# A change to a kernel

A Trainium2 kernel in raw Bass. Each change is traced through the code before it is run; then its result is given, and at the end why.

## The inputs

From the reference program:

~~~python
kernel_name = 'mk_conv_preact_d2_conv_nchw512_r2_31fa46'
~~~

The reference program's inputs, by name, type and shape:

~~~text
x: float32 [8, 256, 32, 32]
L0_conv_w_sta: float32 [128, 256, 1, 1]
L0_conv_b_sta: float32 [128]
L0_conv_w_cv1: float32 [256, 512, 1, 1]
L0_conv_b_cv1: float32 [256]
L0_conv_w_cv2: float32 [256, 512, 1, 1]
L0_conv_b_cv2: float32 [256]
L0_conv_w_cvend: float32 [256, 512, 1, 1]
L0_conv_b_cvend: float32 [256]
L0_conv_w_dwh: float32 [512, 1, 1, 3]
L0_conv_b_dwh: float32 [512]
L0_conv_w_dwv: float32 [512, 1, 3, 1]
L0_conv_b_dwv: float32 [512]
L0_conv_w_ddwh: float32 [512, 1, 1, 3]
L0_conv_b_ddwh: float32 [512]
L0_conv_w_ddwv: float32 [512, 1, 3, 1]
L0_conv_b_ddwv: float32 [512]
L0_conv_w_c1: float32 [512, 512, 1, 1]
L0_conv_b_c1: float32 [512]
L1_conv_w1: float32 [256, 256]
L1_conv_w2: float32 [256, 256]
~~~

## The kernel

This version passes the check below. Parts that the changes do not touch are left out, as marked.

~~~python
import concourse.bass as bass
from concourse import mybir
from contextlib import ExitStack
F32 = mybir.dt.float32
F32R = mybir.dt.float32r
ALU = mybir.AluOpType
ACT = mybir.ActivationFunctionType
AX = mybir.AxisListType.X
RMAX = bass.bass_isa.ReduceOp.max
P = 128
B = 8
C = 256
CT = C // P
H = W = 32
N = H * W
HALF = 512
C4 = 512
KT = C4 // P
LEVELS = 3
WP = W + 4
GROUP = C // 32
T_POOL = 0.9
K2 = 25
LOWEST = -3.4028235e38
STAGES = 4
# ... lines 26 to 30 left out
    def __init__(self, sem, per, credit=0):
        self.sem, self.per, self.credit = sem, per, credit
    def at(self, image, k):
        return image * self.per + k + self.credit
class Steps:
    def __init__(self, eng, counted, image, k=0):
        self.eng, self.counted, self.image, self.k = eng, counted, image, k
    def did(self, ins):
        self.k += 1
# ... lines 40 to 46 stand in the diff
    return ap.rearrange("p (h w) -> p h w", w=W)
class Chain:
    def __init__(self, ctx, nc):
        def sb(name, shape):
            return ctx.enter_context(nc.sbuf_tensor(name, shape, F32))
# ... lines 52 to 97 stand in the diff
        self.add(own, self.sum_b[:, :, :], sa[:, :, 0:W], sa[:, :, 2:W + 2])
        self.add(own, self.tall_sum[:, 2:H + 2], self.sum_b[:, :, :], self.zero[:, :, 4:WP])
        self.add(own, self.sum_rows(), self.tall_sum[:, 0:H + 2], self.tall_sum[:, 1:H + 3])
    def box_sums_end(self, pool, i, level):
        own = Steps(pool, self.summed, i, 6 * level + 4)
        sv = self.sum_rows()
        self.add(own, self.sum_b[:, :, :], sv[:, 0:H], sv[:, 2:H + 2])
        self.add(own, self.sum_b[:, :, :], self.sum_b[:, :, :], self.tall_sum[:, 4:H + 4])
    def add(self, own, out, in0, in1, first=False):
        if not first:
            own.wait()
# ... lines 109 to 144 stand in the diff
        self.nc, self.chain = nc, chain
        self.second = ctx.enter_context(nc.sbuf_tensor("pooled", [P, N], F32))
        self.shared = ctx.enter_context(nc.sbuf_tensor("q_all", [P, KT, N], F32R))
        self.other = None
        self.second_in = Signal(ctx.enter_context(nc.semaphore("pooled_second_in")), 16)
        self.others_in = Signal(ctx.enter_context(nc.semaphore("pooled_others_in")), 16)
        self.stored = [ctx.enter_context(nc.semaphore(f"stored{u}")) for u in range(2)]
        self.hi_done = Signal(ctx.enter_context(nc.semaphore("pooled_hi")), KT)
        self.lo_done = Signal(ctx.enter_context(nc.semaphore("pooled_lo")), KT)
        self.levels = levels.rearrange("(l b) p n -> b p l n", b=B)
# ... lines 155 to 162 left out
    def raw(self, k):
        if k == 0:
            return self.chain.inner(0)
# ... lines 166 to 173 stand in the diff
        wait(dve, self.hi_done, i, n + 1)
        self.nc.vector.tensor_tensor(image2d(self.lo(k)), self.raw(k), image2d(self.hi(k)).bitcast(F32),
                                     ALU.subtract).then_inc(self.lo_done.sem, 1)
def phase_a(nc, x, w, consts, keep, levels, rmc, box, chain, pooled):
    with ExitStack() as ctx:
        def sb(name, shape, dt=F32):
            return ctx.enter_context(nc.sbuf_tensor(name, shape, dt))
        def sem(name):
            return ctx.enter_context(nc.semaphore(name))
# ... lines 183 to 186 left out
        stem = (pooled.second, chain.work_b)
        raw, at = {}, 0
        space = x_all[:, 0:3].rearrange("p b t n -> p (b t n)")
        for k, (tiles, cols) in SPLIT.items():
# ... lines 191 to 193 left out
        mv = sb("mv", [P, B * CT, 2])
# ... lines 195 to 198 left out
        ps = ctx.enter_context(nc.psum_tensor("ps_a", [P, 2, N], F32))
# ... lines 200 to 207 left out
        var_done = sem("a_var_done")
# ... lines 209 to 214 stand in the diff
        stem_done = sem("a_stem_done")
        max_done = sem("a_max_done")
        box_ready = sem("a_box_ready")
        stored = pooled.stored
# ... lines 219 to 226 left out
        def _(sp):
# ... lines 228 to 234 left out
            def store(n, u):
                sp.wait_ge(stem_done, n + 3)
                sp.dma_start(levels[n], stem[u][:, :]).then_inc(stored[u], 16)
# ... lines 238 to 244 stand in the diff
        @block.scalar
        def _(act):
# ... lines 247 to 253 left out
            def silu(n, u):
# ... lines 255 to 257 left out
                nc.scalar.activation(stem[u][:, :], ps[:, u], ACT.Silu, bias=keep["b_sta"]).then_inc(stem_done, 1)
# ... lines 259 to 268 stand in the diff
                    silu(pair * 2 + u, u)
# ... lines 270 to 316 left out
        def _(dve):
# ... lines 318 to 372 left out
            dve.wait_ge(box_in, 16)
# ... lines 374 to 379 stand in the diff
            return ctx.enter_context(nc.sbuf_tensor(name, shape, dt))
        def sem(name):
            return ctx.enter_context(nc.semaphore("b_" + name))
# ... lines 383 to 385 left out
        e_hi = sb("e_hi", [P, 2, N], F32R)
        e_lo = sb("e_lo", [P, 2, N], F32R)
        ey_hi = sb("ey_hi", [P, 2, N], F32R)
        ey_lo = sb("ey_lo", [P, 2, N], F32R)
# ... lines 390 to 397 left out
        ps_e = ctx.enter_context(nc.psum_tensor("ps_e", [P, N], F32))
        ps_ey = ctx.enter_context(nc.psum_tensor("ps_ey", [P, N], F32))
        loaded = [sem(f"loaded{u}") for u in range(2)]
        turned = sem("turned")
        exp_done, e_hi_done, e_lo_done = sem("exp_done"), sem("e_hi_done"), sem("e_lo_done")
        ey_done, ey_hi_done, ey_lo_done = sem("ey_done"), sem("ey_hi_done"), sem("ey_lo_done")
        sum_e_done, sum_ey_done = sem("sum_e_done"), sem("sum_ey_done")
# ... lines 405 to 407 left out
        eps_set, gate = sem("eps_set"), sem("gate")
        stored = pooled.stored
        block = ctx.enter_context(nc.Block())
        def images(eng, head, step, tail, unroll_final=False):
# ... lines 412 to 457 left out
        def _(pe):
            def turn(q, u):
                n = q * 2 + u
                pe.wait_ge(loaded[u], q * 16 + 16)
                pe.wait_ge(ey_done, n + 1)
# ... lines 463 to 494 stand in the diff
            def step(level, q, h, u, m, behind, ahead, final):
# ... lines 496 to 504 left out
        def _(act):
# ... lines 506 to 529 left out
            def step(level, q, h, u, m, behind, ahead, final):
                estimate(q, u)
                if ahead == 2:
# ... lines 533 to 542 stand in the diff
        @block.gpsimd
# ... lines 544 to 570 left out
        def _(dve):
# ... lines 572 to 599 left out
            def step(level, q, h, u, m, behind, ahead, final):
# ... lines 601 to 606 left out
                if m == 0:
                    chain.column_maxima(dve, 0, level)
# ... lines 609 to 615 stand in the diff
                    maximum(q - 1, B // 2 - 1, 1)
# ... lines 617 to 624 left out
    keep = {k: ctx.enter_context(nc.sbuf_tensor("k_" + k, v, F32)) for k, v in shapes.items()}
    at = 0
    for k, n in COLUMNS.items():
        keep[k] = keep["columns"][:, at:at + n]
# ... lines 629 to 631 left out
    for k, (tiles, cols) in SPLIT.items():
        for part in ("_hi", "_lo"):
# ... lines 634 to 637 left out
    ident = np.eye(P, dtype=np.float32)
# ... lines 639 to 642 left out
def columns(inputs):
# ... lines 644 to 646 left out
    cols = [tiles(inputs["L0_conv_b_" + k]) for k in ("sta", "cv1", "cv2", "cvend", "c1")]
    names = ("dwh", "dwv", "ddwh", "ddwv")
    cols += [inputs["L0_conv_w_" + k].reshape(KT, P, 3).transpose(1, 0, 2).reshape(P, -1) for k in names]
    cols += [tiles(inputs["L0_conv_b_" + k]) for k in names]
# ... lines 651 to 658 stand in the diff
        def signal(name, per, credit=0):
            return Signal(ctx.enter_context(nc.semaphore("c_" + name)), per, credit)
# ... lines 661 to 665 left out
        pooled.other = f_all
# ... lines 667 to 669 left out
        q_hi, q_lo = q_all[:, 0:CT], q_all[:, CT:KT]
# ... lines 671 to 678 stand in the diff
        stats = sb("c_stats", [P, CT, 2, 6])
        mv = sb("c_mv", [P, CT, 2])
# ... lines 681 to 685 left out
        slots = [ctx.enter_context(nc.psum_tensor(f"slot{n}", [P, N], F32)) for n in range(3)]
        ps_o = ctx.enter_context(nc.psum_tensor("ps_o", [P, HALF], F32))
        ps_ot = ctx.enter_context(nc.psum_tensor("ps_ot", [P, HALF], F32))
        x_loaded = signal("x_loaded", 16)
        stored = signal("stored", 16)
        cv = signal("cv", 2 * CT)
        y_ready = signal("y_ready", KT)
        taps_centre = signal("taps_centre", KT * STAGES)
        taps = signal("taps", 2 * KT * STAGES)
        a_hi_done = signal("a_hi", KT)
        a_lo_done = signal("a_lo", KT)
        c1 = signal("c1", KT)
# ... lines 698 to 711 left out
        qv = signal("qv", 4)
        qv_hi = signal("qv_hi", 4)
        qv_lo = signal("qv_lo", 4)
        scores = signal("scores", TILES)
        maxed = signal("maxed", TILES)
        prob_done = signal("prob", TILES)
        turned = signal("turned", TILES, credit=TILES)
        pt_hi_done = signal("pt_hi", TILES)
        pt_lo_done = signal("pt_lo", TILES)
# ... lines 721 to 729 left out
        def steps(eng, step):
            step(0, True, False, True)
            with eng.Fori(1, B - 1) as i:
# ... lines 733 to 748 stand in the diff
            return [(0, 0), (0, 1), (1, 0), (0, 2), (1, 1), (0, 3), (1, 2), (2, 0),
# ... lines 750 to 758 stand in the diff
        def wait_before(eng, i, n, attn):
            c, s = schedule(attn)[n]
            if s:
                wait(eng, taps, i, finished(c, s - 1, attn))
            else:
# ... lines 764 to 782 stand in the diff
                    sp.dma_start(out_v[i - 1], x1[:, :, :]).then_inc(stored.sem, 16)
                    wait(sp, stored, i - 1, 16)
# ... lines 785 to 793 left out
        def _(pool):
            def inputs_lo(i, n):
# ... lines 796 to 804 stand in the diff
                    nc.gpsimd.tensor_tensor(rstd[:, :], spread[:, :], keep["minus_half"][:, 0:CT], ALU.pow).then_inc(rstd_done.sem, 1)
                if attn and conv:
# ... lines 807 to 826 stand in the diff
            def released(use, i, own):
# ... lines 828 to 850 stand in the diff
                            between()
                    last.then_inc(cv.sem, 1)
                def cols(m):
                    return slice(m * P, (m + 1) * P)
# ... lines 855 to 909 left out
                        last = nc.tensor.transpose(slot[:, cols(m)], prob[:, cols(m)], keep["ident"][:, :])
# ... lines 911 to 923 left out
                        last = nc.tensor.transpose(ps_ot[:, cols(d)], mixed[:, t % 2, cols(d)], keep["ident"][:, :])
# ... lines 925 to 933 left out
# ... lines 934 to 940 stand in the diff
# ... lines 941 to 944 left out
                if attn:
# ... lines 946 to 962 left out
                    for t in range(TILES):
# ... lines 964 to 967 left out
# ... lines 968 to 973 stand in the diff
                    if not conv:
# ... lines 975 to 987 stand in the diff
        def _(act):
            def step(i, conv, attn, chained):
# ... lines 990 to 993 left out
                    nc.scalar.activation(y[:, c], slots_of["cv", k][:, :], ACT.Silu, bias=bias).then_inc(y_ready.sem, 1)
                def centre_tap(n):
# ... lines 996 to 999 left out
                    nc.scalar.activation(dst, src, ACT.Identity, scale=keep["taps"][:, s, c, 1:2],
                                         bias=keep["b_taps"][:, s, c:c + 1]).then_inc(taps_centre.sem, 1)
                def exponent(t):
# ... lines 1003 to 1010 stand in the diff
                    wait(act, turned, i - 1, t + 1)
                    nc.scalar.copy(pt_hi[:, t % 2], slots_of["t", t][:, :]).then_inc(pt_hi_done.sem, 1)
# ... lines 1013 to 1015 left out
                def gated_hi(m):
                    wait(act, gated, i, m + 1)
                    nc.scalar.copy(y_hi[:, m], y[:, m]).then_inc(y_hi_done.sem, 1)
                def scale_mixed(t):
# ... lines 1020 to 1033 stand in the diff
                    for n in range(CT):
# ... lines 1035 to 1050 left out
                if attn:
                    for k in range(4):
# ... lines 1053 to 1056 left out
                        else:
                            nc.scalar.copy(v_all[:, k - 2], src).then_inc(qv_hi.sem, 1)
                        if k == 2:
# ... lines 1060 to 1068 stand in the diff
                    for t in range(TILES):
                        if t > 1:
                            scale_mixed(t - 2)
                        if t:
                            turned_hi(t - 1)
# ... lines 1074 to 1079 stand in the diff
                            centre_tap(BEFORE + t + 1)
# ... lines 1081 to 1085 left out
                        inputs_hi(2)
# ... lines 1087 to 1106 stand in the diff
                if conv:
                    for m in range(CT):
# ... lines 1109 to 1120 stand in the diff
            def step(i, conv, attn, chained):
                def outer_taps(n):
                    c, s, src, dst = stage(n, attn)
# ... lines 1124 to 1134 left out
                        nc.vector.scalar_tensor_tensor(o, u, keep["taps"][:, s, c, tap:tap + 1], o, ALU.mult, ALU.add).then_inc(taps.sem, 1)
                def turned_lo(t):
                    wait(dve, pt_hi_done, i - 1, t + 1)
                    nc.vector.tensor_tensor(pt_lo[:, t % 2], slots_of["t", t][:, :], pt_hi[:, t % 2].bitcast(F32),
                                            ALU.subtract).then_inc(pt_lo_done.sem, 1)
# ... lines 1140 to 1151 left out
                    nc.vector.scalar_tensor_tensor(y[:, m], slots_of["c1", m][:, :], keep["b_c1"][:, m:m + 1], y[:, m],
                                                   ALU.add, ALU.mult).then_inc(gated.sem, 1)
                def gated_lo(m):
                    wait(dve, y_hi_done, i, m + 1)
                    nc.vector.tensor_tensor(y_lo[:, m], y[:, m], y_hi[:, m].bitcast(F32), ALU.subtract).then_inc(y_lo_done.sem, 1)
                def add_l0(m):
                    wait(dve, x_loaded, i, 16)
                    wait(dve, ended, i, m + 1)
                    nc.vector.tensor_tensor(x1[:, m], a[:, m], x1[:, m], ALU.add).then_inc(added.sem, 1)
# ... lines 1161 to 1167 stand in the diff
                    wait(dve, group_mean, i - 1, 1)
                    small.did(nc.vector.tensor_tensor(dev[:, :], mv[:, :, 0], ps_o[:, 0:CT], ALU.subtract))
# ... lines 1170 to 1184 left out
                if not conv:
                    for t in range(CT):
                        wait(dve, f_hi_done, i - 1, t + 1)
                        nc.vector.tensor_tensor(f_lo[:, t], a[:, t], f_hi[:, t].bitcast(F32), ALU.subtract).then_inc(f_lo_done.sem, 1)
# ... lines 1189 to 1194 stand in the diff
                    for k in range(4):
# ... lines 1196 to 1208 left out
                    for t in range(TILES):
# ... lines 1210 to 1213 left out
                        if conv and t:
# ... lines 1215 to 1269 stand in the diff
                    dve.sem_inc(stats_gate, 1)
# ... lines 1271 to 1275 left out
def program(nc, x, w, consts, levels, out):
    with ExitStack() as ctx:
# ... lines 1278 to 1289 stand in the diff
    from concourse.bass_utils import run_bass_kernel_spmd
# ... lines 1291 to 1299 left out
    levels = nc.dram_tensor("levels", ((LEVELS + 1) * B, P, N), F32, kind="Internal").ap()
# ... lines 1301 to 1307 left out
~~~

## The check

Each version is built for the chip and then run in the instruction-level simulator with its race detector on. The run must end, and the outputs must be finite and agree with the reference within bounds. A version can fail by a data race, a semaphore race, a deadlock, NaN or inf, wrong values, a read of memory that it has not written, or a refusal by the build. The simulator fills memory that was never written with NaN and refuses most reads of bytes that still belong to an earlier tile.

## Change 1, to the kernel above

~~~diff
--- before.py
+++ after.py
@@ -40,7 +40,7 @@
         ins.then_inc(self.counted.sem, 1)
     def wait(self):
         self.eng.wait_ge(self.counted.sem, self.counted.at(self.image, self.k))
-MIX = 7
+MIX = 8
 def wait(eng, sig, image, k):
     eng.wait_ge(sig.sem, sig.at(image, k))
 def image2d(ap):
@@ -52,46 +52,54 @@
         def counted(name, per):
             return Signal(ctx.enter_context(nc.semaphore("chain_" + name)), per)
         self.nc = nc
-        self.stem = sb("chain_in", [P, N])
-        self.wide = sb("wide", [P, LEVELS + 1, H, WP])
+        self.wide = sb("wide", [P, LEVELS + 1, N])
+        self.pairs = sb("pairs", [P, H, WP])
+        self.tall = sb("tall", [P, H + 4, W])
+        self.work_a = sb("work_a", [P, (H + 2) * W])
+        self.work_b = sb("work_b", [P, N])
+        self.loaded = counted("loaded", 16)
+        self.zeroed = counted("zeroed", LEVELS)
+        self.done = counted("done", MIX * LEVELS)
+        self.summed = counted("summed", 6 * LEVELS)
+        self.turned = counted("turned", LEVELS)
+        self.hi_done = counted("hi", LEVELS)
+        self.lo_done = counted("lo", LEVELS)
+        self.boxed = counted("boxed", LEVELS)
+        self.borders = ctx.enter_context(nc.semaphore("chain_borders"))
+        self.gate = ctx.enter_context(nc.semaphore("chain_gate"))
+        self.n_borders = 2 + 2
+    def borrow(self, ctx):
+        def sb(name, shape):
+            return ctx.enter_context(self.nc.sbuf_tensor(name, shape, F32))
         self.zero = sb("zero", [P, H, WP])
-        self.tall = sb("tall", [P, H + 4, W])
         self.tall_sum = sb("tall_sum", [P, H + 4, W])
         self.sum_a = sb("sum_a", [P, (H + 2) * W])
         self.sum_b = sb("sum_b", [P, H, W])
-        self.work_a = sb("work_a", [P, (H + 2) * W])
-        self.work_b = sb("work_b", [P, N])
-        self.loaded = counted("loaded", 16)
-        self.padded = counted("padded", 1 + LEVELS)
-        self.done = counted("done", MIX * LEVELS)
-        self.summed = counted("summed", 6 * LEVELS)
-        self.averaged = counted("averaged", LEVELS)
-        self.borders = ctx.enter_context(nc.semaphore("chain_borders"))
-        self.gate = ctx.enter_context(nc.semaphore("chain_gate"))
-        self.n_borders = 2 + 2 * LEVELS + 1
     def inner(self, k):
-        return self.wide[:, k, :, 2:2 + W]
+        return image2d(self.wide[:, k])
     def set_sum_borders(self):
         self.nc.gpsimd.memset(self.zero[:, :, :], 0.0).then_inc(self.borders, 1)
         self.nc.gpsimd.memset(self.tall_sum[:, :, :], 0.0).then_inc(self.borders, 1)
     def set_max_borders(self):
-        for k in range(LEVELS):
-            self.nc.vector.memset(self.wide[:, k, :, 0:2], LOWEST).then_inc(self.borders, 1)
-            self.nc.vector.memset(self.wide[:, k, :, 2 + W:WP], LOWEST).then_inc(self.borders, 1)
+        self.nc.vector.memset(self.pairs[:, :, :], LOWEST).then_inc(self.borders, 1)
         self.nc.vector.memset(self.tall[:, :, :], LOWEST).then_inc(self.borders, 1)
-    def pad_first(self, act, i):
-        wait(act, self.loaded, i, 16)
-        self.nc.scalar.copy(self.inner(0), image2d(self.stem[:, :])).then_inc(self.padded.sem, 1)
-        self.nc.scalar.copy(self.zero[:, :, 2:2 + W], image2d(self.stem[:, :])).then_inc(self.padded.sem, 1)
-    def pad_next(self, act, i, level):
-        wait(act, self.done, i, MIX * level)
+    def zero_first(self, act):
+        wait(act, self.loaded, 0, 16)
+        self.zero_level(0)
+    def zero_next(self, act, level):
+        wait(act, self.done, 0, MIX * level)
         act.sem_inc(self.gate, 1)
-        self.nc.scalar.copy(self.zero[:, :, 2:2 + W], self.inner(level)).then_inc(self.padded.sem, 1)
-    def average(self, act, i, level):
-        wait(act, self.summed, i, 6 * (level + 1))
-        self.nc.scalar.mul(self.sum_b[:, :, :], self.sum_b[:, :, :], (1.0 - T_POOL) / K2).then_inc(self.averaged.sem, 1)
+        self.zero_level(level)
+    def zero_level(self, level):
+        self.nc.scalar.copy(self.zero[:, :, 2:2 + W], self.inner(level)).then_inc(self.zeroed.sem, 1)
+    def turned_hi(self, act, i, level, slot, hi):
+        wait(act, self.turned, i, level + 1)
+        self.nc.scalar.copy(hi, slot).then_inc(self.hi_done.sem, 1)
+    def turned_lo(self, dve, i, level, slot, hi, lo):
+        wait(dve, self.hi_done, i, level + 1)
+        self.nc.vector.tensor_tensor(lo, slot, hi.bitcast(F32), ALU.subtract).then_inc(self.lo_done.sem, 1)
     def box_sums_start(self, pool, i, level):
-        wait(pool, self.padded, i, 2 + level)
+        wait(pool, self.zeroed, i, 1 + level)
         own = Steps(pool, self.summed, i, 6 * level)
         sa = self.sum_a[:, :].rearrange("p (h w) -> p h w", w=WP - 2)
         self.add(own, sa, self.zero[:, :, 0:WP - 2], self.zero[:, :, 1:WP - 1], first=True)
@@ -109,36 +117,47 @@
         own.did(self.nc.gpsimd.tensor_tensor(out, in0, in1, ALU.add))
     def sum_rows(self):
         return self.sum_a[:, :].rearrange("p (h w) -> p h w", w=W)
-    def maxima(self, dve, i, level):
-        self.row_maxima(dve, i, level)
-        self.column_maxima(dve, i, level)
+    def maxima(self, dve, i, level, *steps):
+        src, pairs, tall = self.inner(level), self.pairs, self.tall
+        m4, four = image2d(self.work_b[:, :]), image2d(self.work_a[:, 0:N])
+        mv = self.work_a[:, :].rearrange("p (h w) -> p h w", w=W)
+        for step in steps or range(MIX - 1):
+            own = Steps(dve, self.done, i, MIX * level + step)
+            if step == 0:
+                wait(dve, self.loaded, i, 16)
+                self.larger(own, pairs[:, :, 2:W + 1], src[:, :, 0:W - 1], src[:, :, 1:W], first=True)
+            elif step == 1:
+                own.did(self.nc.vector.tensor_copy(pairs[:, :, 1:W + 2:W], src[:, :, 0:W:W - 1]))
+            elif step == 2:
+                self.larger(own, four, pairs[:, :, 0:W], pairs[:, :, 2:W + 2])
+            elif step == 3:
+                self.larger(own, tall[:, 2:H + 2], four, pairs[:, :, 3:W + 3])
+            elif step == 4:
+                self.larger(own, mv, tall[:, 0:H + 2], tall[:, 1:H + 3])
+            elif step == 5:
+                self.larger(own, m4, mv[:, 0:H], mv[:, 2:H + 2])
+            else:
+                self.larger(own, m4, m4, tall[:, 4:H + 4])
     def row_maxima(self, dve, i, level):
-        wait(dve, self.padded, i, 1)
-        own = Steps(dve, self.done, i, MIX * level)
-        mh = self.work_a[:, :].rearrange("p (h w) -> p h w", w=WP - 2)
-        m4 = image2d(self.work_b[:, :])
-        src = self.wide[:, level]
-        self.larger(own, mh, src[:, :, 0:WP - 2], src[:, :, 1:WP - 1], first=True)
-        self.larger(own, m4, mh[:, :, 0:W], mh[:, :, 2:W + 2])
-        self.larger(own, self.tall[:, 2:H + 2], m4, src[:, :, 4:WP])
+        self.maxima(dve, i, level, *range(4))
     def column_maxima(self, dve, i, level):
-        own = Steps(dve, self.done, i, MIX * level + 3)
-        mv = self.work_a[:, :].rearrange("p (h w) -> p h w", w=W)
-        m4 = image2d(self.work_b[:, :])
-        self.larger(own, mv, self.tall[:, 0:H + 2], self.tall[:, 1:H + 3])
-        self.larger(own, m4, mv[:, 0:H], mv[:, 2:H + 2])
-        self.larger(own, m4, m4, self.tall[:, 4:H + 4])
+        self.maxima(dve, i, level, *range(4, MIX - 1))
     def larger(self, own, out, in0, in1, first=False):
         if not first:
             own.wait()
         own.did(self.nc.vector.tensor_tensor(out, in0, in1, ALU.max))
-    def mixture(self, dve, i, level):
-        wait(dve, self.averaged, i, level + 1)
-        own = Steps(dve, self.done, i, MIX * level + 6)
+    def mixture(self, dve, i, level, sums):
+        own = Steps(dve, self.done, i, MIX * level + MIX - 1)
         own.wait()
-        own.did(self.nc.vector.scalar_tensor_tensor(self.inner(level + 1), image2d(self.work_b[:, :]), T_POOL,
-                                                    self.sum_b[:, :, :], ALU.mult, ALU.add))
+        own.did(self.nc.vector.scalar_tensor_tensor(self.inner(level + 1), sums, (1.0 - T_POOL) / K2 / T_POOL,
+                                                    image2d(self.work_b[:, :]), ALU.mult, ALU.add))
         own.wait()
+    def mixture_of_sums(self, dve, level):
+        wait(dve, self.summed, 0, 6 * (level + 1))
+        self.mixture(dve, 0, level, self.sum_b[:, :, :])
+    def mixture_of_boxes(self, dve, i, level, slot):
+        wait(dve, self.boxed, i, level + 1)
+        self.mixture(dve, i + 1, level, image2d(slot))
 class Pooled:
     ORDER = (0, 2, 1, 3)
     def __init__(self, ctx, nc, levels, chain):
@@ -166,8 +185,7 @@
         return image2d(self.second[:, :] if k == 2 else self.lo(k).bitcast(F32))
     def split_hi(self, act, i, n):
         k = self.ORDER[n]
-        if k:
-            wait(act, self.second_in if k == 2 else self.others_in, i, 16)
+        wait(act, {0: self.chain.loaded, 2: self.second_in}.get(k, self.others_in), i, 16)
         self.nc.scalar.copy(image2d(self.hi(k)), self.raw(k)).then_inc(self.hi_done.sem, 1)
     def split_lo(self, dve, i, n):
         k = self.ORDER[n]
@@ -209,6 +227,7 @@
         eps_done = sem("a_eps_done")
         rstd_done = sem("a_rstd_done")
         shift_done = sem("a_shift_done")
+        scaled_done = sem("a_scaled_done")
         split_done, low_done = sem("a_split_done"), sem("a_low_done")
         xn_done = sem("a_xn_done")
         sta_done = sem("a_sta_done")
@@ -238,7 +257,7 @@
             store(0, 0)
             store(1, 1)
             sp.wait_ge(stored[0], 16)
-            sp.dma_start(chain.stem[:, :], levels[0]).then_inc(chain.loaded.sem, 16)
+            sp.dma_start(chain.wide[:, 0], levels[0]).then_inc(chain.loaded.sem, 16)
             with sp.Fori(1, B // 2) as pair:
                 for u in range(2):
                     store(pair * 2 + u, u)
@@ -259,10 +278,12 @@
             silu(0, 0)
             silu(1, 1)
             act.wait_ge(weights_in, 16 * (1 + len(SPLIT)))
+            for k in range(1, KT):
+                nc.scalar.mul(keep["cv1"][:, k], keep["cv1"][:, k], T_POOL ** k).then_inc(scaled_done, 1)
             for k in SPLIT:
                 nc.scalar.copy(keep[k + "_hi"][:, :, :], raw[k]).then_inc(split_done, 1)
             act.wait_ge(chain.borders, chain.n_borders)
-            chain.pad_first(act, 0)
+            chain.zero_first(act)
             with act.Fori(1, B // 2) as pair:
                 for u in range(2):
                     act.wait_ge(stored[u], pair * 16)
@@ -374,6 +395,22 @@
             nc.vector.tensor_copy(box[:, :], box_raw[:, :]).then_inc(box_ready, 1)
             for n in range(B - 3, B):
                 maximum(n)
+def box_sum(nc, pe, box, out, hi, lo, lo_ready):
+    rows, bank = P // W, HALF // W
+    started = set()
+    for part in (hi, lo):
+        if part is lo:
+            pe.wait_ge(*lo_ready)
+        for k in range(N // P):
+            first, end = max(rows * k - 2, 0), min(rows * k + rows + 2, H)
+            for b in range(first // bank, (end - 1) // bank + 1):
+                r0, r1 = max(first, b * bank), min(end, (b + 1) * bank)
+                c0 = (r0 - (rows * k - 2)) * W
+                last = nc.tensor.matmul(out[:, r0 * W:r1 * W], part[:, k * P:(k + 1) * P],
+                                        box[:, c0:c0 + (r1 - r0) * W], start=(b not in started),
+                                        stop=(part is lo and k == N // P - 1), skip_group_check=True)
+                started.add(b)
+    return last
 def phase_b(nc, keep, levels, rmc, box, chain, pooled):
     with ExitStack() as ctx:
         def sb(name, shape, dt=F32):
@@ -463,32 +500,16 @@
                 for k in range(N // P):
                     last = nc.tensor.transpose(ps_t[:, u, k * P:(k + 1) * P], y_in[:, u, k * P:(k + 1) * P], keep["ident"][:, :])
                 last.then_inc(turned, 1)
-            def box_sum(out, hi, lo, lo_ready):
-                rows, bank = P // W, HALF // W
-                started = set()
-                for part in (hi, lo):
-                    if part is lo:
-                        pe.wait_ge(*lo_ready)
-                    for k in range(N // P):
-                        first, end = max(rows * k - 2, 0), min(rows * k + rows + 2, H)
-                        for b in range(first // bank, (end - 1) // bank + 1):
-                            r0, r1 = max(first, b * bank), min(end, (b + 1) * bank)
-                            c0 = (r0 - (rows * k - 2)) * W
-                            last = nc.tensor.matmul(out[:, r0 * W:r1 * W], part[:, k * P:(k + 1) * P],
-                                                    box[:, c0:c0 + (r1 - r0) * W], start=(b not in started),
-                                                    stop=(part is lo and k == N // P - 1), skip_group_check=True)
-                            started.add(b)
-                return last
             def sum_e(q, u):
                 n = q * 2 + u
                 pe.wait_ge(e_hi_done, n + 1)
                 pe.wait_ge(newton_done, n * 2 + 1)
-                box_sum(ps_e, e_hi[:, u], e_lo[:, u], (e_lo_done, n + 1)).then_inc(sum_e_done, 1)
+                box_sum(nc, pe, box, ps_e, e_hi[:, u], e_lo[:, u], (e_lo_done, n + 1)).then_inc(sum_e_done, 1)
             def sum_ey(q, u):
                 n = q * 2 + u
                 pe.wait_ge(ey_hi_done, n + 1)
                 pe.wait_ge(y_done, n + 2)
-                box_sum(ps_ey, ey_hi[:, u], ey_lo[:, u], (ey_lo_done, n + 3)).then_inc(sum_ey_done, 1)
+                box_sum(nc, pe, box, ps_ey, ey_hi[:, u], ey_lo[:, u], (ey_lo_done, n + 3)).then_inc(sum_ey_done, 1)
             def head(level, final):
                 for u in range(2):
                     turn(level * (B // 2), u)
@@ -533,10 +554,8 @@
                     exponent(q + 1, u)
                 if ahead:
                     product_hi(q + u, 1 - u)
-                if m == B - 3:
-                    chain.average(act, 0, level)
                 if m == B - 2 and not final:
-                    chain.pad_next(act, 0, level + 1)
+                    chain.zero_next(act, level + 1)
             nc.scalar.preload_act_table_set(EXP_LN)
             act.wait_ge(eps_set, 1)
             images(act, head, step, lambda level, q, final: None)
@@ -609,7 +628,7 @@
                 if behind and not final:
                     maximum(q - 1 + u, h - 1 + u, 1 - u)
                 if m == B - 3:
-                    chain.mixture(dve, 0, level)
+                    chain.mixture_of_sums(dve, level)
             def tail(level, q, final):
                 divide(q - 1, 1)
                 if not final:
@@ -651,8 +670,9 @@
     return np.ascontiguousarray(np.concatenate(cols, axis=1))
 TILES = N // P
 BEFORE = KT * STAGES - TILES
+TURN_AT, BOX_AT = 1, TILES - 2
 ORDER = (2, 3, 0, 1)
-def phase_c(nc, x, out, keep, levels, chain, pooled):
+def phase_c(nc, x, out, keep, levels, box, chain, pooled):
     with ExitStack() as ctx:
         def sb(name, shape, dt=F32):
             return ctx.enter_context(nc.sbuf_tensor(name, shape, dt))
@@ -671,8 +691,10 @@
         v_hi, v_lo = (v_all[:, k:k + CT].rearrange("p t (m c) -> p (t m) c", c=C) for k in (0, CT))
         pt_hi, pt_lo = pt_all[:, 0:2], pt_all[:, 2:4]
         a_hi, a_lo, y_hi, y_lo = f_all, q_all, v_all, pt_all
-        prob = chain.stem
+        prob = pooled.second
         mixed = sb("mixed", [P, 2, C])
+        between = sb("between", [P, 2, N])
+        zt_hi, zt_lo = sb("zt_hi", [P, N], F32R), sb("zt_lo", [P, N], F32R)
         minus_max = sb("c_minus_max", [P, TILES])
         row_sum = sb("row_sum", [P, TILES])
         row_inv = sb("row_inv", [P, TILES])
@@ -733,16 +755,29 @@
                 step(i, True, True, True)
             step(B - 1, True, True, False)
             step(B, False, True, False)
-        def slot_uses(conv, attn):
+        def slot_uses(conv, attn, chained):
             uses = [("cv", k) for k in range(2 * CT)] if conv else []
             if attn:
                 uses += [("qv", k) for k in range(4)] + [("s", 0)]
                 for t in range(TILES):
                     uses += [("s", t + 1)] * (t + 1 < TILES) + [("t", t)]
-            return uses + ([("c1", k) for k in range(KT)] + [("ce", k) for k in range(CT)] if conv else [])
-        def slot_plan(conv, attn):
+                    uses += [("zt", 0)] * (chained and t == TURN_AT) + [("zb", 0)] * (chained and t == BOX_AT)
+            elif chained:
+                uses += [("zt", 0), ("zb", 0)]
+            if conv:
+                uses += [("c1", 0)] + ([("zt", 1)] if attn and chained else [])
+                uses += [("c1", 1), ("c1", 2)] + ([] if attn or not chained else [("zt", 1)])
+                if chained and attn:
+                    uses += [("zb", 1), ("c1", 3)]
+                elif chained:
+                    uses += [("c1", 3), ("zb", 1)]
+                else:
+                    uses += [("c1", 3)]
+                uses += [("ce", 0)] + [("zt", 2)] * chained + [("ce", 1)] + [("zb", 2)] * chained
+            return uses
+        def slot_plan(conv, attn, chained):
             first = 1 if attn else 0
-            return {use: slots[(first + n) % 3] for n, use in enumerate(slot_uses(conv, attn))}
+            return {use: slots[(first + n) % 3] for n, use in enumerate(slot_uses(conv, attn, chained))}
         def schedule(attn):
             if attn:
                 return [(c + u, s) for c in range(0, KT, 2) for s in range(STAGES) for u in range(2)]
@@ -750,9 +785,9 @@
                     (1, 3), (2, 1), (3, 0), (2, 2), (3, 1), (2, 3), (3, 2), (3, 3)]
         def stage(n, attn):
             c, s = schedule(attn)[n]
-            between = chain.work_b[:, :] if c % 2 else chain.work_a[:, 0:N]
+            half = between[:, c % 2]
             c = ORDER[c]
-            src, dst = ((y[:, c], between), (between, a[:, c]), (a[:, c], between), (between, a[:, c]))[s]
+            src, dst = ((y[:, c], half), (half, a[:, c]), (a[:, c], half), (half, a[:, c]))[s]
             return c, s, src, dst
         def finished(c, s, attn):
             return 2 * schedule(attn).index((c, s)) + 2
@@ -764,19 +799,16 @@
                 wait(eng, y_ready, i, c + 1)
                 if c > 1:
                     wait(eng, taps, i, finished(c - 2, STAGES - 1, attn))
-                else:
-                    wait(eng, chain.done, i, MIX * LEVELS)
         @block.sync
         def _(sp):
             def load_chain(i):
-                sp.dma_start(chain.stem[:, :], levels[i]).then_inc(chain.loaded.sem, 16)
+                sp.dma_start(chain.wide[:, 0], levels[i]).then_inc(chain.loaded.sem, 16)
             def step(i, conv, attn, chained):
                 if chained:
-                    wait(sp, chain.padded, i, 2)
+                    wait(sp, cv, i, 2 * CT)
+                    load_chain(i + 1)
                     if attn:
-                        wait(sp, turned, i - 2, TILES)
-                    load_chain(i + 1)
-                    wait(sp, pooled.lo_done, i, 2)
+                        wait(sp, turned, i - 1, TILES)
                     pooled.load_second(sp, i + 1)
                 if attn:
                     wait(sp, result, i - 1, TILES)
@@ -796,9 +828,6 @@
                 k = ORDER[n]
                 wait(pool, a_hi_done, i, n + 1)
                 nc.gpsimd.tensor_tensor(a_lo[:, k], a[:, k], a_hi[:, k].bitcast(F32), ALU.subtract).then_inc(a_lo_done.sem, 1)
-            def box_sums(i, level):
-                chain.box_sums_start(pool, i, level)
-                chain.box_sums_end(pool, i, level)
             def step(i, conv, attn, chained):
                 if attn:
                     wait(pool, norm, i - 1, 4)
@@ -807,20 +836,9 @@
                     for t in range(CT):
                         wait(pool, f_hi_done, i - 1, t + 1)
                         nc.gpsimd.tensor_tensor(f_lo[:, t], a[:, t], f_hi[:, t].bitcast(F32), ALU.subtract).then_inc(f_lo_done.sem, 1)
-                if chained:
-                    wait(pool, chain.done, i, MIX * LEVELS)
-                if chained and attn:
-                    box_sums(i + 1, 0)
                 if conv:
                     for n in range(KT):
                         inputs_lo(i, n)
-                        if not attn and n == 0:
-                            chain.box_sums_start(pool, i + 1, 0)
-                        if not attn and n == 1:
-                            chain.box_sums_end(pool, i + 1, 0)
-                if chained:
-                    box_sums(i + 1, 1)
-                    box_sums(i + 1, 2)
             steps(pool, step)
         @block.tensor
         def _(pe):
@@ -828,23 +846,36 @@
                 kind, k = use
                 image = i if own else i - 1
                 return {"cv": (y_ready, image, k + 1), "c1": (gated, image, k + 1), "ce": (ended, image, k + 1),
-                        "qv": (qv_lo, i - 1, k + 1), "s": (prob_done, i - 1, k + 1), "t": (pt_lo_done, i - 1, k + 1)}[kind]
+                        "qv": (qv_lo, i - 1, k + 1), "s": (prob_done, i - 1, k + 1), "t": (pt_lo_done, i - 1, k + 1),
+                        "zt": (chain.lo_done, image, k + 1), "zb": (chain.done, image + 1, MIX * (k + 1))}[kind]
             def step(i, conv, attn, chained):
-                uses, slots_of = slot_uses(conv, attn), slot_plan(conv, attn)
+                uses, slots_of = slot_uses(conv, attn, chained), slot_plan(conv, attn, chained)
+                before = slot_uses(True, True, conv)
                 def claim(kind, k):
                     n = uses.index((kind, k))
                     if n >= 3:
                         wait(pe, *released(uses[n - 3], i, True))
                     elif attn:
-                        wait(pe, *released(slot_uses(True, False)[n - 3], i, False))
+                        wait(pe, *released(before[n - 3], i, False))
                     return slots_of[kind, k]
+                def turn_level(level):
+                    wait(pe, *((chain.done, i + 1, MIX * level) if level else (chain.loaded, i + 1, 16)))
+                    slot = claim("zt", level)
+                    for m in range(N // P):
+                        last = nc.tensor.transpose(slot[:, cols(m)], chain.wide[:, level, cols(m)], keep["ident"][:, :])
+                    last.then_inc(chain.turned.sem, 1)
+                def box_level(level):
+                    wait(pe, chain.hi_done, i, level + 1)
+                    slot = claim("zb", level)
+                    box_sum(nc, pe, box, slot, zt_hi, zt_lo,
+                            (chain.lo_done.sem, chain.lo_done.at(i, level + 1))).then_inc(chain.boxed.sem, 1)
                 def cv1(m, between=None):
                     slot = claim("cv", CT + m)
                     for h in range(2):
                         for k in range(KT):
                             if m == 0 and h == 0 and k:
                                 wait(pe, chain.done, i, MIX * k)
-                            rows = chain.wide[:, k, h * (H // 2):(h + 1) * (H // 2), 2:2 + W]
+                            rows = chain.wide[:, k, h * HALF:(h + 1) * HALF]
                             last = nc.tensor.matmul(slot[:, h * HALF:(h + 1) * HALF], keep["cv1"][:, k, cols(m)], rows,
                                                     start=(k == 0), stop=(k == KT - 1))
                         if h == 0 and between:
@@ -934,7 +965,7 @@
                 if conv:
                     cv2(0)
                     cv2(1)
-                    wait(pe, chain.padded, i, 1)
+                    wait(pe, chain.loaded, i, 16)
                     cv1(0, between=means if attn else None)
                 elif attn:
                     means()
@@ -968,6 +999,10 @@
                         if t and t + 1 < TILES:
                             mix(t - 1)
                         turn(t)
+                        if chained and t == TURN_AT:
+                            turn_level(0)
+                        if chained and t == BOX_AT:
+                            box_level(0)
                     for t in range(TILES - 2, TILES):
                         mix(t)
                     turn_back(TILES - 2)
@@ -975,13 +1010,26 @@
                         turn_back(TILES - 1)
                 if conv:
                     if not attn:
+                        if chained:
+                            turn_level(0)
+                            box_level(0)
                         c1_alone()
+                        if chained:
+                            turn_level(1)
                     for m in range(0 if attn else KT - 1, KT):
                         product_split("c1", m, "c1", tiles_of(a_hi), tiles_of(a_lo), c1, ORDER, when(a_hi_done), when(a_lo_done))
                         if attn and m == 0:
                             turn_back(TILES - 1)
+                            if chained:
+                                turn_level(1)
+                        if chained and m == (2 if attn else KT - 1):
+                            box_level(1)
                     for m in range(CT):
                         product_split("ce", m, "cvend", tiles_of(y_hi), tiles_of(y_lo), cvend, range(KT), when(y_hi_done), when(y_lo_done))
+                        if chained and m == 0:
+                            turn_level(2)
+                        if chained and m == 1:
+                            box_level(2)
             pe.sem_inc(turned.sem, TILES)
             steps(pe, step)
         @block.scalar
@@ -1003,8 +1051,8 @@
                     wait(act, maxed, i - 1, t + 1)
                     if t:
                         wait(act, turned, i - 1, t)
-                    elif chained:
-                        wait(act, chain.padded, i + 1, 2)
+                    else:
+                        wait(act, pooled.lo_done, i - 1, 2)
                     nc.scalar.activation(prob[:, :], slots_of["s", t][:, :], ACT.Exp, bias=minus_max[:, t:t + 1],
                                          accum_out=row_sum[:, t:t + 1]).then_inc(prob_done.sem, 1)
                 def turned_hi(t):
@@ -1020,14 +1068,16 @@
                     wait(act, pv, i - 1, t + 1)
                     wait(act, inverse, i - 1, t + 1)
                     nc.scalar.activation(mixed[:, t % 2], ps_o[:, 0:C], ACT.Copy, scale=row_inv[:, t:t + 1]).then_inc(mixed_done.sem, 1)
-                slots_of = slot_plan(conv, attn)
+                slots_of = slot_plan(conv, attn, chained)
+                def level_hi(level):
+                    chain.turned_hi(act, i, level, slots_of["zt", level][:, :], zt_hi[:, :])
                 if conv and not attn:
                     for n, (c, s) in enumerate(schedule(attn)):
                         if s == 0:
                             silu_cv(c)
                         centre_tap(n)
                         if (c, s) == (KT - 1, 0):
-                            chain.pad_first(act, i + 1)
+                            level_hi(0)
                         if s == STAGES - 1 and c:
                             inputs_hi(c - 1)
                 elif conv:
@@ -1060,9 +1110,6 @@
                             nc.scalar.preload_act_table_set(EXP_LN)
                         if conv and k == 1:
                             centre_tap(BEFORE - 1)
-                if chained and attn:
-                    wait(act, cv, i, 2 * CT)
-                    chain.pad_first(act, i + 1)
                 if attn:
                     if conv:
                         centre_tap(BEFORE)
@@ -1074,6 +1121,8 @@
                         if t == 1 and conv:
                             centre_tap(BEFORE + 1)
                         exponent(t)
+                        if chained and t == TURN_AT + 1:
+                            level_hi(0)
                         if t == TILES - 1:
                             turned_hi(t)
                         if conv and t and BEFORE + t + 1 < KT * STAGES:
@@ -1087,20 +1136,16 @@
                     scale_mixed(TILES - 1)
                 if conv:
                     inputs_hi(KT - 1)
+                if conv:
+                    gated_hi(0)
+                    if chained and attn:
+                        level_hi(1)
+                    gated_hi(1)
+                    if chained and not attn:
+                        level_hi(1)
+                    gated_hi(2)
+                    gated_hi(3)
                 if chained:
-                    chain.average(act, i + 1, 0)
-                    chain.pad_next(act, i + 1, 1)
-                if conv:
-                    for m in range(KT - 1):
-                        gated_hi(m)
-                    if not attn:
-                        gated_hi(KT - 1)
-                if chained:
-                    chain.average(act, i + 1, 1)
-                if conv and attn:
-                    gated_hi(KT - 1)
-                if chained:
-                    chain.pad_next(act, i + 1, 2)
                     wait(act, c1, i, KT)
                     pooled.split_hi(act, i + 1, 0)
                     pooled.split_hi(act, i + 1, 1)
@@ -1109,12 +1154,13 @@
                         wait(act, cvend, i, m + 1)
                         nc.scalar.activation(a[:, m], slots_of["ce", m][:, :], ACT.Silu, bias=keep["b_cvend"][:, m:m + 1]).then_inc(ended.sem, 1)
                         if chained and m == 0:
+                            level_hi(2)
                             pooled.split_hi(act, i + 1, 2)
                             pooled.split_hi(act, i + 1, 3)
-                if chained:
-                    chain.average(act, i + 1, LEVELS - 1)
             for n in range(KT):
                 pooled.split_hi(act, 0, n)
+            for u in range(2):
+                act.wait_ge(pooled.stored[u], 16 * (B // 2) * (LEVELS + 1))
             steps(act, step)
         @block.vector
         def _(dve):
@@ -1161,7 +1207,13 @@
                     wait(dve, added, i, m + 1)
                     for h in range(2):
                         nc.vector.bn_stats(stats[:, m, h, :], x1[:, m, h * HALF:(h + 1) * HALF]).then_inc(bn.sem, 1)
-                slots_of = slot_plan(conv, attn)
+                def level_lo(level):
+                    chain.turned_lo(dve, i, level, slots_of["zt", level][:, :], zt_hi[:, :], zt_lo[:, :])
+                def level_mixture(level):
+                    chain.mixture_of_boxes(dve, i, level, slots_of["zb", level][:, :])
+                def level_maxima(level, *at):
+                    chain.maxima(dve, i + 1, level, *at)
+                slots_of = slot_plan(conv, attn, chained)
                 before = iter(range(BEFORE if attn else KT * STAGES))
                 if attn:
                     small = Steps(dve, norm, i - 1)
@@ -1189,6 +1241,8 @@
                 if conv:
                     for n in before:
                         outer_taps(n)
+                        if chained and not attn and schedule(attn)[n] == (KT - 1, 0):
+                            level_lo(0)
                         if attn and n == BEFORE - 3:
                             break
                 if attn:
@@ -1215,55 +1269,62 @@
                             outer_taps(BEFORE + t)
                         if t + 1 < TILES:
                             maximum(t + 1)
+                        if chained and t == TURN_AT + 2:
+                            level_lo(0)
+                        if chained and 0 < t < TILES - 1:
+                            level_maxima(0, *([0, 1] if t == 1 else [t]))
                         invert(t)
                         if t > 1:
                             add_attention(t - 2)
                     turned_lo(TILES - 1)
-                if chained:
-                    wait(dve, taps, i, 2 * KT * STAGES)
-                    chain.row_maxima(dve, i + 1, 0)
                 if attn:
                     add_attention(TILES - 2)
                 if chained:
-                    chain.column_maxima(dve, i + 1, 0)
-                if chained:
-                    chain.mixture(dve, i + 1, 0)
+                    if not attn:
+                        level_maxima(0)
+                    level_mixture(0)
+                    level_maxima(1, 0, 1, 2)
                 if conv:
                     gate(0)
                 if attn:
                     add_attention(TILES - 1)
                 if chained and attn:
-                    chain.row_maxima(dve, i + 1, 1)
+                    level_lo(1)
+                if chained:
+                    level_maxima(1, 3, 4)
                 if conv:
                     gate(1)
                     gated_lo(0)
-                if chained and attn:
-                    chain.column_maxima(dve, i + 1, 1)
+                if chained:
+                    if not attn:
+                        level_lo(1)
+                    level_maxima(1, 5)
                 if conv:
                     gate(2)
                     gated_lo(1)
+                if chained and attn:
+                    level_maxima(1, 6)
+                    level_mixture(1)
+                if conv:
                     gate(3)
-                    if not attn:
-                        gated_lo(2)
-                        gated_lo(3)
-                if chained and not attn:
-                    chain.maxima(dve, i + 1, 1)
-                if chained:
-                    chain.mixture(dve, i + 1, 1)
-                if conv and attn:
                     gated_lo(2)
                     gated_lo(3)
                 if chained:
+                    if not attn:
+                        level_maxima(1, 6)
+                        level_mixture(1)
+                    level_maxima(2, 0, 1, 2)
                     pooled.split_lo(dve, i + 1, 0)
                     pooled.split_lo(dve, i + 1, 1)
-                    chain.row_maxima(dve, i + 1, 2)
+                    level_maxima(2, 3, 4)
+                    level_lo(2)
                     pooled.split_lo(dve, i + 1, 2)
                     pooled.split_lo(dve, i + 1, 3)
+                    level_maxima(2, 5, 6)
                 if conv:
                     add_l0(0)
                 if chained:
-                    chain.column_maxima(dve, i + 1, 2)
-                    chain.mixture(dve, i + 1, 2)
+                    level_mixture(2)
                 if conv:
                     add_l0(1)
                     wait(dve, bn, i, 4)
@@ -1278,12 +1339,13 @@
         keep = kept_tensors(ctx, nc)
         chain = Chain(ctx, nc)
         pooled = Pooled(ctx, nc, levels, chain)
+        box = ctx.enter_context(nc.sbuf_tensor("box", [P, 8 * W], F32R))
         with ExitStack() as stem_and_levels:
-            box = stem_and_levels.enter_context(nc.sbuf_tensor("box", [P, 8 * W], F32R))
+            chain.borrow(stem_and_levels)
             rmc = stem_and_levels.enter_context(nc.sbuf_tensor("rmc", [P, B], F32))
             phase_a(nc, x, w, consts, keep, levels, rmc, box, chain, pooled)
             phase_b(nc, keep, levels, rmc, box, chain, pooled)
-        phase_c(nc, x, out, keep, levels, chain, pooled)
+        phase_c(nc, x, out, keep, levels, box, chain, pooled)
 def kernel(**inputs):
     import numpy as np
     import concourse.bacc as bacc
~~~

### Trace

1. Diff, in order.
- `MIX` 7 to 8: increments of `chain.done` per level.
- `Chain`: `stem` goes; `wide` becomes [P,4,N]; `pairs` is new; `zero`, `tall_sum`, `sum_a`, `sum_b` move to `borrow`; semaphores `zeroed`, `turned`, `hi`, `lo`, `boxed` are new and `padded`, `averaged` go.
- `maxima` has seven steps plus the mixture; the mixture leaves out the factor `T_POOL`.
- `split_hi` waits `chain.loaded` for k=0.
- Phase A: level 0 is loaded into `wide[:, 0]`; `cv1` weights are scaled by `T_POOL ** k`.
- `box_sum` becomes a module function; phase B uses `zero_next` and `mixture_of_sums`.
- Phase C: `prob` is `pooled.second`; `between`, `zt_hi`, `zt_lo` are new; `slot_uses` gains `zt` and `zb`; box sums move from Pool to PE; SP, ACT and DVE schedules are rewoven.
- `program`: `box` outlives phase B, and `borrow` sits in the inner stack.

2. Scaling. Does dropping T_POOL change values? The mixture writes `work_b + sums*(1-T)/K2/T`, which is the true level divided by T. Level k therefore carries T^-k, and `keep["cv1"][:, k]` is multiplied by T^k. The factors cancel.

3. Window maximum. `pairs` column c, for 2..32, holds max(src[c-2], src[c-1]); step 1 puts src[0] in column 1 and src[31] in column 33; columns 0, 34 and 35 stay LOWEST. Step 2 covers j-2..j+1 and step 3 adds `pairs[j+3]`, j+1..j+2. The window is five wide. Step 1 does not wait, but its columns are disjoint from those of step 0, and step 2 waits for a count of 2. The mixture starts at 8*level+7 and brings the count to 8*(level+1). The counts agree with `MIX * k` on PE.

4. Space. Phase C bytes per partition: wide -2048, stem -4096, pairs +4608, borrowed tensors -(4608+4608+4352+4096) = -17664, box +1024, between +8192, zt +8192. The sum is -1792. Phases A and B: -2048-4096+4608 = -1536. No growth. PSUM is still three two-bank slots plus `ps_o` and `ps_ot`, eight banks.

5. Operand legality. `mixture_of_boxes` has one PSUM input (`sums`) and one SBUF input; the Trainium skill's PSUM page allows VectorE at most one tensor input from PSUM. Pool no longer has box work in phase C. The level transposes write PSUM from PE. Legal.

6. `prob = pooled.second`. Besides `maxed`, `exponent(0)` waits only `pooled.lo_done, i - 1, 2`, while `second` holds image i, split in step i-1. Is this a race? `maxed` comes from a maximum over scores that PE computes after cv2 of image i in the same step, and cv2 needs the split parts of that image; cv2's own waits are left out. On the other side, `load_second(i+1)` waits `turned, i - 1, TILES`, so all of `prob` has been transposed. No race shows in the printed lines.

7. `load_chain(i+1)` overwrites `wide[:, 0]` after `cv, i, 2 * CT`. cv1's last matmul increments cv, so its reads are over. Mixtures write `wide[:, 1..3]` only after `boxed`, which PE issues after cv1. Closed.

8. Slot rotation across steps. Step 0 (chained, no attention): 4+2+4+2+4 = 16 uses, 16 mod 3 = 1, and the next step starts at slot 1. A chained attention step: 4+4+1+15+2+6+4 = 36, mod 3 = 0. Step B-1: 30, mod 3 = 0. `before = slot_uses(True, True, conv)` gives the last three uses of the previous step correctly.

9. Step 0 order. `c1 1` waits for `zt 0` (lo_done 1) and `c1 2` for `zb 0` (done image 1, 8). DVE runs `level_lo(0)` at (KT-1,0), then `level_maxima(0)` and `level_mixture(0)` before `gate(0)`. PE issues `turn_level(0)` and `box_level(0)` before `c1_alone`. Later `zt 1` waits for gated 1, and DVE runs `gate(0)` before `level_lo(1)`. No cycle here.

10. First attention step, i=1. The uses around the tiles are: s0 | s1, t0 | s2, t1, zt0 | s3, t2 | s4, t3 | ... with `TURN_AT` = 1. `claim` waits on `released(uses[n - 3], i, True)`:
- zt0 waits for t0: pt_lo_done of tile 0.
- s3 waits for s2: prob_done 3, from `exponent(2)`.
- t2 waits for t1: pt_lo_done 2.
- s4 waits for zt0: `(chain.lo_done, image, k + 1)`, image 1, k=0, so at(1,1) = 3+1 = 4.

11. Who brings `lo_done` to 4? Step 0 leaves it at 3 (levels 0, 1, 2). The fourth increment is `level_lo(0)` of step 1, which DVE reaches at `t == TURN_AT + 2`, that is t=3. In that trip DVE first has `if t + 1 < TILES: maximum(t + 1)`, which is `maximum(4)`, and only then `level_lo(0)`.

12. Question: can `maximum(4)` finish before PE has claimed s4? The body of `maximum` is left out. `exponent(t)` waits `maxed, i - 1, t + 1` and uses `minus_max[:, t:t + 1]` with `slots_of["s", t]`, so the maximum of tile t is over slot use ("s", t). For tile 4 the scores must exist in s4. PE cannot write s4 until its claim sees lo_done 4. DVE executes its stream in order (the skill gives VectorE a strict FIFO), and a wait on its queue holds back `level_lo(0)`. So PE waits on DVE's `level_lo(0)`, and DVE waits in `maximum(4)` on PE's scores for tile 4.

13. Does anything else break the cycle? `level_lo` has no other call for level 0 in an attention step, and `lo_done` is incremented nowhere else in the printed code. ACT reaches `level_hi(0)` after `exponent(2)`, so hi_done is available, but DVE is not at that wait yet. Before the change, s4 was three uses after t1 and needed only pt_lo_done 2, so the same `maximum(t + 1)` order was harmless. The score and maximum functions are partly unseen, but the claim index comes from `uses` whatever the call site, and a maximum before its scores would be a race in the unchanged code.

14. Remaining places. `zb0` waits for t5, `t7` for s7, `c1 0` for t6, `zt1` for zb0 and `zb1` for zt1. DVE's order there (`level_mixture(0)`, `gate(0)`, `level_lo(1)`) shows no further cycle. The ACT wait on `pooled.stored`, 16*4*4 = 256 per buffer, equals four stores in phase A plus twelve in phase B, if the B stores follow the same u pattern (left out).

15. Weighing. Arithmetic, space, slot parity and the reuse of `second` hold. The cycle between PE's claim of s4 and DVE's order `maximum(4)`, `level_lo(0)` is met in step 1 on every schedule. Forecast: the kernel builds its instruction streams, completes step 0, and stops in the first attention step with PE and DVE waiting on each other.

Verdict before the run: it deadlocks (chance of passing: 7 in 100).

### Result

The version deadlocked.

~~~text
DeadlockException: Deadlock detected!
simulate(): machine quiescent with 31 timeline(s) still parked — deadlock:
  core 0 I-2556: parked on SemWait { wait: SyncWait { sync_type: semaphore, id: 169, ant_name: Some("c_a_hi"), wait_mode: sem_ge_reg, wait_value: None, wait_reg: Some("Pool_tmp_2553") }, receive_overhead_ns: 35 }
  core 0 I-3338: parked on SemWait { wait: SyncWait { sync_type: semaphore, id: 106, ant_name: Some("chain_lo"), wait_mode: sem_ge_reg, wait_value: None, wait_reg: Some("PE_tmp_3335") }, receive_overhead_ns: 29 }
  core 0 I-5476: parked on SemWait { wait: SyncWait { sync_type: semaphore, id: 195, ant_name: Some("c_pv"), wait_mode: sem_ge_reg, wait_value: None, wait_reg: Some("Activation_tmp_5444") }, receive_overhead_ns: 4 }
  core 0 I-6191: parked on SemWait { wait: SyncWait { sync_
~~~

## Trying a fix

Steps 11 and 12 found this fault. The message's second line is their PE wait: I-3338 on chain_lo, the claim of s4 against zt0. The Activation wait on c_pv fits scale_mixed(2), as mix(2) stands behind s4 on PE. The message is cut inside its fourth line, before any Vector wait is named.

~~~diff
--- before.py
+++ after.py
@@ -1268,8 +1268,8 @@
                         if conv and t:
                             outer_taps(BEFORE + t)
+                        if chained and t == TURN_AT + 2:
+                            level_lo(0)
                         if t + 1 < TILES:
                             maximum(t + 1)
-                        if chained and t == TURN_AT + 2:
-                            level_lo(0)
                         if chained and 0 < t < TILES - 1:
                             level_maxima(0, *([0, 1] if t == 1 else [t]))
~~~

At t = 3 level_lo(0) now needs only level_hi(0), which follows exponent(2) and needs the maximum of tile 2, taken in trip 1. So lo_done reaches 4, PE claims s4, and maximum(4) gets its scores. The later claims, s5 on pt_lo 3 through zb2 on ended 1, close in order. No count, slot or space changes. The remaining risk is a race that the early stop hid, likely around prob in pooled.second or in left-out lines; it weighs moderately. Chance of passing: 77 in 100.

The patched version passed the check.

The run confirms the cause for the simulator; the patched version was not run on a chip. The patch cures the fault: `level_lo(0)` no longer stands behind the maximum that depends on it. No printed part of the change is given up, though `maximum(4)` now stands behind the wait on `chain.hi_done`. The message names `chain_lo` without a count, so the tie of I-3338 to the claim of s4 rests on the trace and on the passing run. The tie of `c_pv` to `scale_mixed(2)` guesses at left-out lines. No other printed place needs the same mend.

## Why change 1 failed

The deciding rule comes from the code: a claim in the three-slot rotation waits for the use three places earlier, so the release of that use must not stand behind anything that needs the new claim's result, on the releasing engine or through another one. Before the change, s4 followed t1 in its slot and needed only `pt_lo_done`. The Trainium skill's TensorE page gives VectorE a strict FIFO, so a chip would hang too (not run).

The trace in hindsight. The forecast was right. Steps 10 to 12 decided it, and they hold. Recounting gives the same 16, 36 and 30 uses, -1792 and -1536 bytes, and 256 for `pooled.stored`.

Steps 12 and 13 rested on the left-out bodies of `maximum` and the score function; the passing run, with only the order of `maximum(4)` and `level_lo(0)` changed, bears that reading out. Step 6 leaned on cv2's unprinted waits, and step 14 on the unprinted phase B stores. The patched version keeps both of those and passes, which settles them for the simulator. It also bears out step 14's finding of no further cycle.

To carry over. When a new use is inserted into a rotating slot list, recompute which earlier use each later claim waits on, and check that its release does not stand behind anything that needs the later claim's result, whether on the releasing engine or through the waits of another.
